# A change to a kernel

A Trainium2 kernel in raw Bass. Each change is traced through the code before it is run; then its result is given, and at the end why.

## The inputs

From the reference program:

~~~python
kernel_name = 'mk_conv_attn_hybrid_d2_conv_nchw768_r4_b6fe8a'
~~~

The reference program's inputs, by name, type and shape:

~~~text
x: float32 [4, 192, 16, 16]
L0_conv_w1: float32 [2, 8, 24, 24]
L0_conv_b1: float32 [2, 8, 24]
L0_conv_w2: float32 [2, 8, 24, 24]
L0_conv_b2: float32 [2, 8, 24]
L1_attn_w_qkv: float32 [192, 576]
L1_attn_b_qkv: float32 [576]
L1_attn_w_proj: float32 [192, 192]
L1_attn_b_proj: float32 [192]
L1_ffn_w_gate: float32 [192, 16]
L1_ffn_expert_bias: float32 [16]
L1_ffn_wg: float32 [16, 192, 384]
L1_ffn_wu: float32 [16, 192, 384]
L1_ffn_wd: float32 [16, 384, 192]
L1_ffn_swg: float32 [192, 384]
L1_ffn_swu: float32 [192, 384]
L1_ffn_swd: float32 [384, 192]
~~~

## The kernel

This version passes the check below. Parts that the changes do not touch are left out, as marked.

~~~python
from contextlib import ExitStack
import numpy as np
import concourse.bass as bass
from concourse import mybir
F32 = mybir.dt.float32
BF16 = mybir.dt.bfloat16
F16 = mybir.dt.float16
F32R = mybir.dt.float32r
I32 = mybir.dt.int32
U32 = mybir.dt.uint32
ALU = mybir.AluOpType
ACT = mybir.ActivationFunctionType
AX = mybir.AxisListType
B, C, H, W = 4, 192, 16, 16
N = H * W
TOK = B * N
# ... lines 17 to 20 left out
MA = 80
# ... lines 22 to 34 left out
E, TOPK, FF = 16, 2, 384
FC = FF // 128
TILE = 128
HALF = TILE // 2
HALVES_MAX = (TOK * TOPK + E * (HALF - 1)) // HALF
TILES = (HALVES_MAX + 1) // 2 // 2 * 2 + 1
SURE = TOK * TOPK // TILE
PAIRS = (TILES - 1) // 2
# ... lines 43 to 45 left out
GU = 2 * FF + FF
# ... lines 47 to 97 left out
    before = (p[:, None] < p[None, :]) * 1.0
# ... lines 99 to 103 left out
F_IDENT = F_INV + 3 * N
F_IOTA = F_IDENT + 128
# ... lines 106 to 109 left out
def program(nc, a, out):
    ctx = ExitStack()
    with ctx:
# ... lines 113 to 116 left out
        xhat_rows = nc.dram_tensor("xhat_rows", [TOK, C], F32).ap()
        pair_rows = nc.dram_tensor("pair_rows", [TOK * TOPK + TILE, C], F32).ap()
# ... lines 119 to 121 left out
        ident = table(F_IDENT, F_IOTA)
# ... lines 123 to 126 left out
        before, ones, upto = cb[:, 0:128], cb[:, 128:256], cb[0:E, 256:256 + E]
# ... lines 128 to 137 left out
        at = [0]
        def carve(cols, start=None):
            at[0] = (at[0] if start is None else start) + cols
            assert at[0] <= MAIN, at[0]
            return main[:, at[0] - cols:at[0]]
# ... lines 143 to 149 left out
        assert at[0] <= (E - LATE) * GU
# ... lines 151 to 156 left out
        assert at[0] == E * GU
        wgate = sb("wgate", [128, 3, E])
        carve(0, E * GU + 4 * (GU + DN) + 4 * TILE - 40 * N)
        assert at[0] >= (E - LATE) * GU
# ... lines 161 to 165 left out
        x_base = at[0]
        assert x_base == E * GU + 4 * (GU + DN) + 4 * TILE
# ... lines 168 to 172 left out
        after_xT = at[0]
# ... lines 174 to 177 left out
        after_o = at[0]
# ... lines 179 to 193 left out
        xhat_start = at[0]
        xhat = carve(NT * C).rearrange("p (t c) -> p t c", t=NT)
        after_xhat = at[0]
# ... lines 197 to 202 left out
        assert at[0] <= after_o
        is_part = carve(NT * TOPK * 64, after_o).bitcast(F16).rearrange("p (s q) -> p s q", s=NT * TOPK)
        assert at[0] <= xhat_start
# ... lines 206 to 208 left out
        slot_token = carve(32).bitcast(I32)
        slot_pair = carve(32).bitcast(U32)
        expert_i = carve(64).bitcast(I32)
        used_i = carve(2).bitcast(I32)
# ... lines 213 to 219 left out
        top_i = carve(NT * 8).bitcast(U32).rearrange("p (t k) -> p t k", t=NT)
        top_f = carve(NT * TOPK).rearrange("p (t k) -> p t k", t=NT)
        temporary = at[0]
# ... lines 223 to 232 left out
        padded = carve(64).bitcast(BF16)
        ended = carve(32).bitcast(BF16)
        is_tile = carve(NT * TOPK * 16).bitcast(F16).rearrange("p (s q) -> p s q", s=NT * TOPK)
        id_tile = carve(NT * TOPK * 16).bitcast(F16).rearrange("p (s q) -> p s q", s=NT * TOPK)
# ... lines 237 to 250 stand in the diff
            queue.dma_start(y_back[:, t].rearrange("p k c -> p (k c)"),
                            pair_rows[TOPK * TILE * t:TOPK * TILE * (t + 1), :].rearrange("(p k) c -> p (k c)", k=TOPK)).then_inc(back[t], 16)
        def store_half(queue, k):
            queue.dma_start(out[B - 1].rearrange("(k p) h w -> k p (h w)", k=2)[k], out_T[0:CH, B - 1, k]).then_inc(S["stored"], 16)
        gu_e = lambda e: main[:, bass.ds(e * GU, GU)]
        dn_e = lambda e: down_all[:, bass.ds(e * DN, DN)]
        grid = ctx.enter_context(nc.psum_tensor("grid", [128, QUAD, 512], F32))
        bank = [grid[:, i, :] for i in range(QUAD)] + [ctx.enter_context(nc.psum_tensor(f"bank{i}", [128, 512], F32)) for i in range(QUAD, 8)]
# ... lines 259 to 262 left out
        xT_done xT_ready v_bias_ready v_bias_done out_bias_ready first_done first_ready odd_rows_set dense_done dense_ready v_done v_ready smax_done smax_ready rT_done shift_ready
        st_done exp_ready pv_done by_query_ready recip_ready den_ready norm_ready proj_done attn_ready
        stats2 mv2 refined std2 rstd2 xhat2_ready xhat2_last xhat2_stored x2T_done x2T_ready
# ... lines 266 to 272 stand in the diff
        gathered = [sem(f"gathered{p}") for p in range(2)]
        y_stored = [sem(f"y_stored{p}") for p in range(2)]
# ... lines 275 to 292 stand in the diff
        def shared_down_bank(u):
            return bank[(3, 1, 7, 6)[u]]
        def outT_bank(b, k=0):
# ... lines 296 to 309 left out
        def score_banks(n):
            i = 2 if n == SPAN - 2 else 0
            return slice(i, i + 2)
# ... lines 313 to 318 left out
        def wait_spread(engine, m):
            p = (m - 1) // 2
            copies = sum(len(dense_copies(c)) for c in range(p % 2, p + 1, 2))
            engine.wait_ge(spread_qk[p % 2], 16 * copies)
        def dense_copies(p):
            quads = dense_quads(p)
            slot = quads[0] % (2 * QUADS)
            together = [slice(0, 2)] if len(quads) == 2 and slot + 1 < 2 * QUADS else [slice(f, f + 1) for f in range(len(quads))]
# ... lines 327 to 339 left out
        def load_blocks(queue, dst, src, sem, k):
            i, o = slice(BLK * k, BLK * k + BLK), slice(BLK * k, BLK * k + BLK)
            im = slice(IM + BLK * k, IM + BLK * k + BLK)
# ... lines 343 to 347 left out
        def _(sp):
# ... lines 349 to 360 left out
            for rows, m, start in ((slice(0, 128), 0, 0), (slice(0, 128), 1, C - 128), (slice(64, 128), 2, 128), (slice(0, 64), 2, 0)):
                for part in range(2):
                    sp.dma_start(w_d[rows, m, :, part, :], a["w_qkv"][start:start + rows.stop - rows.start, part * C:(part + 1) * C]
# ... lines 364 to 376 left out
            sp.dma_start(shared_gu[:, 0:FF], a["swg"][0:128, :]).then_inc(S["ld_shared"], 16)
            sp.dma_start(shared_gu[:, FF:2 * FF], a["swu"][C - 128:C, :]).then_inc(S["ld_shared"], 16)
            sp.dma_start(shared_gu[64:128, 2 * FF:], a["swg"][128:C, :]).then_inc(S["ld_shared"], 16)
            sp.dma_start(shared_gu[0:64, 2 * FF:], a["swu"][0:C - 128, :]).then_inc(S["ld_shared"], 16)
# ... lines 381 to 383 left out
            def load_gate_up(start, end):
                for cols, rows, src, source_rows in ((slice(0, FF), slice(0, 128), "wg", slice(0, 128)),
                                                     (slice(FF, 2 * FF), slice(0, 128), "wu", slice(C - 128, C)),
                                                     (slice(2 * FF, GU), slice(64, 128), "wg", slice(128, C)),
                                                     (slice(2 * FF, GU), slice(0, 64), "wu", slice(0, C - 128))):
                    sp.dma_start(gu_all[rows, start:end, cols],
# ... lines 390 to 431 left out
        def _(pool):
# ... lines 433 to 457 left out
            nc.gpsimd.tensor_scalar(first_slot_h, iota[:, 0:32], float(TILE), None, ALU.mult).then_inc(S["tables_ready"], 1)
            nc.gpsimd.tensor_copy(pair_id_h, pair_id).then_inc(S["tables_ready"], 1)
            def store_rows(t):
                pool.dma_start(xhat_rows[128 * t:128 * t + 128, :], xhat2[:, t, :]).then_inc(S["xhat2_stored"], 16)
# ... lines 462 to 466 left out
            for b in range(B - 1):
                tiles = slice(2 * b, 2 * b + 2)
# ... lines 469 to 483 left out
            for i, t in enumerate(LAST):
                pool.wait_ge(S["xhat2_last"], i + 1)
                store_rows(t)
# ... lines 487 to 529 stand in the diff
                nc.gpsimd.tensor_tensor(y_back[:, t, 0, :], y_back[:, t, 0, :], tok_b[:, t, :], ALU.add).then_inc(S["own_ready"], 1)
        @block.scalar
        def _(act):
            for b in (0, 2):
# ... lines 534 to 540 left out
            for b in range(B):
                act.wait_ge(S["spec_done"], 2 * b + 1)
                act.activation(spec[:, 0:2, b * MODES:(b + 1) * MODES],
                               bank[2 * b][:, 0:2 * MODES].rearrange("p (q m) -> p q m", q=2), ACT.Copy).then_inc(S["spec_act"], 1)
# ... lines 545 to 561 left out
            def token_major(s):
# ... lines 563 to 566 left out
                act.activation(dst, src, ACT.Copy).then_inc(S["tok_ready"], 1)
# ... lines 568 to 570 left out
            def xT_rows(b):
                act.wait_ge(S["xT_done"], b + 1)
                act.activation(xT[:, b, :, :], bank[4 + b][:, :].rearrange("p (k n) -> p k n", k=2), ACT.Copy).then_inc(S["xT_ready"], 1)
            def first_queries_keys():
                act.wait_ge(S["ld_bias"], 16 * 8)
                act.wait_ge(S["first_done"], 1)
                for part, src in enumerate((bank[4], bank[7])):
                    act.activation(qk_sb[:, 0, part], src[:, 0:N], ACT.Identity, bias=first_bias[:, part:part + 1]).then_inc(S["first_ready"], 1)
            def dense_rows(p):
# ... lines 580 to 582 left out
                for form, m in enumerate(dense_quads(p)):
                    j = m % QUADS
                    act.activation(dense[:, p % 2, form, :], dense_bank(p, form), ACT.Identity, bias=dense_bias[:, j:j + 1]).then_inc(S["dense_ready"], 1)
            def values(b):
# ... lines 587 to 591 left out
                for h in range(2):
                    act.activation(v_sb[:, b % 2, h, :, 0:HD], value_bank(b, h).rearrange("p (h d) -> p h d", d=HD), ACT.Copy).then_inc(S["v_ready"], 1)
            def tokens_for_experts(b):
                act.wait_ge(S["x2T_done"], b + 1)
                if b == B - 1:
                    for h in range(2):
                        act.wait_ge(S["x2T_done"], b + h + 1)
                        act.activation(x2T[:, b, :, 128 * h:128 * h + 128], last_x2T_bank(h)[:, 0:256].rearrange("p (k n) -> p k n", k=2), ACT.Copy).then_inc(S["x2T_ready"], 1)
                    return
                act.activation(x2T[:, b, :, :], x2T_bank(b)[:, :].rearrange("p (k n) -> p k n", k=2), ACT.Copy).then_inc(S["x2T_ready"], 1)
# ... lines 602 to 641 left out
            act.activation(warm_silu, eps_col, ACT.Silu)
            tokens_for_experts(3)
            shared_silu(0)
            act.wait_ge(S["gap_ready"], 1)
# ... lines 646 to 656 stand in the diff
                if not (isinstance(t, int) and t < 2):
                    act.wait_ge(S["down_done"], t - 1)
                for h in range(2):
                    act.activation(w_dn[:, p, h, :], dn_e(expert(t, h)), ACT.Copy).then_inc(S["w_dn_ready"], 1)
            def gate(t, p):
                act.wait_ge(S["gate_up_done"], t + 1)
# ... lines 663 to 696 stand in the diff
                act.activation(y_back[:, t, 0, :], y_back[:, t, 0, :], ACT.Copy, scale=weight[:, t, 0:1]).then_inc(S["share_ready"], 1)
            shared_silu(FC)
            act.wait_ge(S["scattered"], 1)
            for t in range(1, NT, 2):
# ... lines 701 to 707 left out
            for b in range(B - 1):
                act.wait_ge(S["outT_done"], b + 1)
                act.activation(out_T[0:CH, b, :, :], outT_bank(b)[0:CH, :].rearrange("p (k n) -> p k n", k=2), ACT.Copy).then_inc(S["outT_ready"], 1)
            act.wait_ge(S["outT_done"], B)
            act.activation(out_T[0:CH, B - 1, 0, :], outT_bank(B - 1)[0:CH, 0:N], ACT.Copy).then_inc(S["outT_ready"], 1)
# ... lines 713 to 715 left out
        def _(dve):
# ... lines 717 to 719 left out
            def fold(b):
                dve.wait_ge(ld_pix[b], 16)
                for y, op in enumerate((ALU.add, ALU.subtract)):
# ... lines 723 to 739 left out
            for u, (v, dst) in enumerate(spectrum_units()):
# ... lines 741 to 747 left out
            for rows, m, part in ((slice(0, 128), 0, 0), (slice(0, 128), 1, 1), (slice(64, 128), 2, 0), (slice(0, 64), 2, 1)):
                vec.tensor_copy(w_first[rows, m, :].rearrange("p (x t) -> p x t", t=2)[:, :, 0],
                                w_d[rows, m, 0, part, :]).then_inc(S["w_spread"], 1)
# ... lines 751 to 786 left out
            def step(instruction):
                steps[0] += 1
                instruction.then_inc(S["route"], 1)
                dve.wait_ge(S["route"], steps[0])
# ... lines 791 to 799 left out
            def top_two(part):
                tiles = LOGIT_PARTS[part]
                sl = slice(tiles.start, tiles.stop)
# ... lines 803 to 809 left out
                step(vec.tensor_copy(top_f[:, sl], top_i[:, sl, 0:TOPK]))
                step(vec.tensor_tensor(chosen[:, sl], iota[:, 0:E].unsqueeze(1).unsqueeze(1).broadcast_to([128, len(tiles), TOPK, E]),
# ... lines 812 to 838 left out
            for half in range(2):
                statistics(HALVES[half], "stats_ready", "mv_ready", lambda t: dve.wait_ge(S["tok_ready"], 2 * (t // 4) + t % 2 + 1))
                if half == 0:
                    add_input(2)
                normal(HALVES[half], xhat, half, "std_ready", "rstd_ready", "xhat_ready")
                if half == 0:
# ... lines 845 to 892 left out
            step(vec.tensor_scalar(over[0:E, :], bank[4][0:E, 256:384], HALF / 2 - 0.5, ROUND * HALF, ALU.add, ALU.add))
            vec.tensor_scalar(padded[0:E, :], over[0:E, :], ROUND * HALF, None, ALU.subtract).then_inc(S["padded_ready"], 1)
            dve.wait_ge(S["base_done"], 1)
            step(vec.tensor_tensor(at_slot, chosen, bank[5][:, 0:NT * E].rearrange("p (t e) -> p t e", t=NT)
                                   .unsqueeze(2).broadcast_to([128, NT, TOPK, E]), ALU.mult))
            step(vec.reduce_sum(slot_f.rearrange("p (t k) -> p t k", t=NT), at_slot, AX.X))
            step(vec.tensor_scalar(slot_round, slot_f, 0.5 - TILE / 2, ROUND * TILE, ALU.add, ALU.add))
            put(vec.tensor_scalar(base_h, slot_round, ROUND * TILE, None, ALU.subtract))
            put(vec.scalar_tensor_tensor(part_h, slot_round, ROUND * TILE, slot_f, ALU.subtract, ALU.subtract))
            dve.wait_ge(S["route"], steps[0] - 1)
            pairs = NT * TOPK
            dve.wait_ge(S["tables_ready"], 3)
            step(vec.tensor_tensor(is_tile, first_slot_h.unsqueeze(1).broadcast_to([128, pairs, 32]),
                                   base_h.unsqueeze(2).broadcast_to([128, pairs, 32]), ALU.is_equal))
            vec.tensor_tensor(id_tile, is_tile, pair_id_h.unsqueeze(2).broadcast_to([128, pairs, 32]), ALU.mult).then_inc(S["id_tile_ready"], 1)
            dve.wait_ge(S["route"], steps[0])
            vec.tensor_tensor(is_part, iota_h.unsqueeze(1).broadcast_to([128, pairs, 128]),
                              part_h.unsqueeze(2).broadcast_to([128, pairs, 128]), ALU.is_equal).then_inc(S["is_part_ready"], 1)
# ... lines 911 to 917 left out
            vec.tensor_scalar(slot_token, pair_i, 1, None, ALU.logical_shift_right).then_inc(S["slot_token_ready"], 1)
            dve.wait_ge(S["experts_done"], 1)
            vec.tensor_scalar(expert_i[0:1, :], bank[4][0:1, 448:512], float(E - 1), None, ALU.min).then_inc(S["expert_ready"], 1)
# ... lines 921 to 928 left out
            vec.tensor_copy(used_i[0:1, 0:1], tile_used[0:1, 0:1]).then_inc(S["used_ready"], 1)
            dve.wait_ge(S["used_ready"], 3)
            vec.tensor_scalar(used_i[0:1, 1:2], used_i[0:1, 0:1], 1, None, ALU.logical_shift_right).then_inc(S["expert_ready"], 1)
            def hidden_rows(t, p):
                dve.wait_ge(S["silu_ready"], t + 1)
                dve.wait_ge(S["gate_up_done"], t + 1)
# ... lines 935 to 976 stand in the diff
                    dve.wait_ge(S["own_ready"], t + 1)
                dve.wait_ge(S["share_ready"], t + 1)
                vec.scalar_tensor_tensor(y_back[:, t, 1, :], y_back[:, t, 1, :], weight[:, t, 1:2], y_back[:, t, 0, :], ALU.mult, ALU.add).then_inc(S["mixed"], 1)
# ... lines 980 to 992 left out
        def _(pe):
            mm, tr = nc.tensor.matmul, nc.tensor.transpose
            pe.wait_ge(S["idle_set"], 1)
            for _ in range(IDLE):
                mm(bank[2 * B - 1][:, 0:512], idle_rows[:, 0:128], idle_rows, start=True, stop=True)
            pe.wait_ge(S["ld_fwd"], 16)
            pe.wait_ge(S["zeroed"], 4)
            for u in range(2 * B):
                b = u // 2
                for y in range(2):
                    if u % 2 == 0:
                        pe.wait_ge(S["folded_ready"], 2 * b + y + 1)
                    for q in range(2):
                        col = y * C + (2 * (u % 2) + q) * GC
                        at_mode = q * MODES + y * (MODES // 2)
                        for r in range(2):
                            last = mm(bank[u][IM * r:IM * r + IM, at_mode:at_mode + MODES // 2], folded[:, b, col:col + IM],
# ... lines 1010 to 1012 left out
            for v in range(2 * GROUPS):
# ... lines 1014 to 1020 left out
                mm(bank[4 + v % 4][:, 0:2 * MODES], w1[:, q, :, :], spec[:, q, bp * 2 * MODES:(bp + 1) * 2 * MODES],
# ... lines 1022 to 1025 left out
            for u, (dst, _) in enumerate(spectrum_units()):
# ... lines 1027 to 1030 left out
                for q in range(GROUPS):
                    if k < 2:
                        m = (2 * pair + k) * MODES
                        last = mm(dst[:, 2 * q * GC:2 * (q + 1) * GC], hid[:, q, m:m + MA], w2[:, q, :, :], start=True, stop=True)
                    else:
                        for bb in range(2):
                            m = (2 * pair + bb) * MODES + MA
                            for r in range(2):
                                last = mm(dst[IM * r:IM * r + MB, bb * C + q * GC:bb * C + (q + 1) * GC], hid[:, q, m:m + MB],
# ... lines 1040 to 1042 left out
            def inverse(z, blocks=range(2)):
# ... lines 1044 to 1047 left out
                for j in blocks:
                    for k in range(3):
                        for bb in range(2):
                            b, rows = 2 * pair + bb, slice(0, 128 if k == 1 else MA)
                            y = y_high[:, b, :] if k == 1 else y_low[0:MA, b, :, k // 2, :]
                            last = mm(bank[4 + z][64 * bb:64 * bb + 64, j * C:(j + 1) * C], inv[rows, k, (2 * jj + j) * 64:(2 * jj + j) * 64 + 64],
# ... lines 1054 to 1056 left out
            def token_major(s):
# ... lines 1058 to 1061 left out
                for i in range(3):
                    if s == 3 and i == 0:
                        pe.wait_ge(S["out_bias_ready"], 1)
                    last = tr(bank[s][:, 128 * i:128 * i + 128], img[:, pair, 256 * i + 128 * h:256 * i + 128 * h + 128], ident)
                last.then_inc(S["tok_done"], 1)
            def xhat_T(b):
# ... lines 1068 to 1071 left out
                for k in range(2):
                    for h in range(2):
                        last = tr(bank[4 + b][:, 256 * k + 128 * h:256 * k + 128 * h + 128], xhat[:, 2 * b + h, k * (C - 128):k * (C - 128) + 128], ident)
                last.then_inc(S["xT_done"], 1)
            def project_first():
# ... lines 1077 to 1080 left out
                for part in range(2):
                    mm(dst[part], w_first[:, part, :], xT[:, 0, part, :], start=True, stop=False)
                for part in range(2):
                    rows = slice(64 - 64 * part, 128 - 64 * part)
                    last = mm(dst[part], w_first[rows, 2, :], xT[rows, 0, 1 - part, :], start=False, stop=True)
# ... lines 1086 to 1092 left out
            def project_pair(p):
# ... lines 1094 to 1102 left out
                for form, m in enumerate(quads):
                    if form and attended[0]:
                        pe.wait_ge(S["norm_ready"], attended[0])
                    mm(dense_bank(p, form), w_d[:, form, m % QUADS].rearrange("p s n -> p (s n)"), xT[:, m // QUADS, form, :], start=True, stop=False)
                for form, m in enumerate(quads):
                    rows = slice(64 - 64 * form, 128 - 64 * form)
# ... lines 1109 to 1111 left out
            def project_v(b):
# ... lines 1113 to 1123 left out
                for h in range(2):
                    rows = slice(64 - 64 * h, 128 - 64 * h)
# ... lines 1126 to 1134 left out
            def pair_for_max(n, qh):
# ... lines 1136 to 1145 left out
                for h in range(2):
                    if qh == 0 and 2 * n + h >= 5:
                        pe.wait_ge(S["smax_ready"], 2 * n + h - 2)
                    rows = slice(64 * pair + 32 * h, 64 * pair + 32 * h + 32)
# ... lines 1150 to 1165 left out
            def pair_scores(n, kh):
# ... lines 1167 to 1175 left out
                for h in range(2):
                    rows = slice(64 * pair + 32 * h, 64 * pair + 32 * h + 32)
# ... lines 1178 to 1309 left out
            def shared_gate_up(u, images=range(2), phases=range(2)):
                half, f = u // FC, u % FC
                cols = slice(N * images.start, N * images.stop)
                batch = slice(2 * half + images.start, 2 * half + images.stop)
                if 0 in phases:
                    for m in range(2):
                        mm(bank[shared_banks(u)[m]][:, cols], shared_gu[:, m * FF + 128 * f:m * FF + 128 * f + 128],
                           x2T[:, batch, m, :], start=True, stop=False)
                if 1 in phases:
                    for m in range(2):
                        rows = slice(64 - 64 * m, 128 - 64 * m)
                        last = mm(bank[shared_banks(u)[m]][:, cols], shared_gu[rows, 2 * FF + 128 * f:2 * FF + 128 * f + 128],
                                  x2T[rows, batch, 1 - m, :], start=False, stop=True)
                        if images.stop == 2:
                            last.then_inc(S["su_done" if m else "sg_done"], 1)
            def shared_down(u, parts=range(FC)):
                for f in parts:
                    for h in range(2):
                        t = 2 * u + h
                        last = mm(shared_down_bank(u)[:, h * C:(h + 1) * C], hid_s[:, f, 128 * (t % 4):128 * (t % 4) + 128],
# ... lines 1330 to 1332 left out
            def count(tiles):
                pe.wait_ge(S["member_ready"], tiles.stop // 2)
                for t in tiles:
                    last = mm(bank[4][0:E, 256:384], member[:, t, :], ones, start=(t == 0), stop=(t == NT - 1))
                if tiles.stop == NT:
                    last.then_inc(S["count_done"], 1)
            def rank_all():
                rank = bank[5][:, 0:NT * E].rearrange("p (t e) -> p t e", t=NT)
                mm(rank, before, member, start=True, stop=False, skip_group_check=True)
                for t in range(NT - 1):
                    mm(rank[:, t + 1:, :], ones, member[:, t:t + 1, :].broadcast_to([128, NT - 1 - t, E]),
                       start=False, stop=False, skip_group_check=True)
            def base():
                pe.wait_ge(S["padded_ready"], 1)
                rank = bank[5][:, 0:NT * E].rearrange("p (t e) -> p t e", t=NT)
                mm(rank, padded[0:E, :], before[0:E, 0:E].unsqueeze(1).broadcast_to([E, NT, E]), start=False, stop=True,
                   skip_group_check=True).then_inc(S["base_done"], 1)
                mm(bank[4][0:E, 384:448], upto, padded[0:E, 0:64], start=True, stop=True).then_inc(S["end_done"], 1)
            def slot_tokens():
                pe.wait_ge(S["is_part_ready"], 1)
                pe.wait_ge(S["id_tile_ready"], 1)
                for s in range(NT * TOPK):
                    last = mm(bank[5][:, 128:160], is_part[:, s, :], id_tile[:, s, :], start=(s == 0), stop=(s == NT * TOPK - 1))
                last.then_inc(S["inv_done"], 1)
            def keep_busy(n):
                for _ in range(n):
                    mm(bank[0][:, 0:512].rearrange("p (a n) -> p a n", a=4), ones, ones.unsqueeze(1).broadcast_to([128, 4, 128]), start=True, stop=True)
            def tile_experts():
                pe.wait_ge(S["ended_ready"], 1)
                mm(bank[4][0:1, 448:512], ones[0:E, 0:1], ended[0:E, :], start=True, stop=True).then_inc(S["experts_done"], 1)
            pe.wait_ge(S["ld_shared"], 5 * 16)
            pe.wait_ge(S["ld_attn"], 9 * 16)
            first, second = range(0, 1), range(1, 2)
# ... lines 1366 to 1369 left out
            shared_gate_up(0, first)
# ... lines 1371 to 1382 left out
            shared_gate_up(2, first)
# ... lines 1384 to 1388 left out
            for u in range(NT // 4):
                shared_down(u, low)
            pe.wait_ge(S["ld_gu"], LD_GU)
# ... lines 1392 to 1405 stand in the diff
                    pe.wait_ge(S["shared_ready"], 2)
                pe.wait_ge(S["w_gu_ready"], 2 * t + 1)
                if not (isinstance(t, int) and t < 2):
                    pe.wait_ge(S["silu_ready"], t - 1)
# ... lines 1410 to 1465 stand in the diff
            shared_gate_up(FC + 1)
            pe.wait_ge(S["hid_s_ready"], FC + 1)
            shared_gate_up(FC + 2)
            def out_columns(b, rows_of, begins, ends):
                for k in range(2):
                    for h in range(2):
                        last = mm(outT_bank(b, k)[0:CH, 256 * k + 128 * h:256 * k + 128 * h + 128], rows_of(2 * b + h)[:, k * CH:(k + 1) * CH], ident,
# ... lines 1473 to 1502 left out
~~~

## The check

Each version is built for the chip and then run in the instruction-level simulator with its race detector on. The run must end, and the outputs must be finite and agree with the reference within bounds. A version can fail by a data race, a semaphore race, a deadlock, NaN or inf, wrong values, a read of memory that it has not written, or a refusal by the build. The simulator fills memory that was never written with NaN and refuses most reads of bytes that still belong to an earlier tile.

## Change 1, to the kernel above

~~~diff
--- before.py
+++ after.py
@@ -237,14 +237,16 @@
         assert at[0] <= MAIN - 4 * C
         xg = carve(2 * C, x_base + B * 2 * N).rearrange("p (s c) -> p s c", s=2)
         silu = carve(2 * FF).rearrange("p (s f) -> p s f", s=2)
-        hiddenT = carve(FF)
+        hiddenT_even = carve(FF)
         y_out = carve(2 * C).rearrange("p (s c) -> p s c", s=2)
         assert at[0] <= after_xT
         hidden = carve(2 * FF, temporary).rearrange("p (s f) -> p s f", s=2)
         w_gu = carve(2 * 2 * GU, E * GU).rearrange("p (s h f) -> p s h f", s=2, h=2)
         w_dn = carve(2 * 2 * DN).rearrange("p (s h f) -> p s h f", s=2, h=2)
-        xgT = carve(2 * 2 * TILE).rearrange("p (s k n) -> p s k n", s=2, k=2)
+        hiddenT = [hiddenT_even, carve(FF)]
         assert at[0] <= x_base
+        xgT = carve(2 * 2 * 2 * TILE, after_o).rearrange("p (g s k n) -> p g s k n", g=2, s=2, k=2)
+        assert at[0] <= xhat_start
         y_back = carve(NT * TOPK * C, 0).rearrange("p (t k c) -> p t k c", t=NT, k=TOPK)
         out_T = carve(B * 2 * N).rearrange("p (b k n) -> p b k n", b=B, k=2)
         def read_back(queue, t):
@@ -266,7 +268,7 @@
         logits_done gap_ready other_ready route member_ready tables_ready rank_done count_done base_done end_done inv_done
         padded_ready ended_ready is_part_ready id_tile_ready experts_done expert_ready used_ready loop_act loop_dve pair_ready slot_pair_ready scattered slot_token_ready
         sg_done su_done silu_s_ready hid_s_ready shared_done shared_ready
-        xg_done xgT_ready w_gu_ready w_gu_first w_dn_ready gate_up_done silu_ready hidden_ready hT_done hT_ready down_done y_out_ready
+        xg_done xgT_ready w_gu_ready w_rest_ready w_gu_first gate_up_begun gathered_first w_dn_ready gate_up_done silu_ready hidden_ready hT_done hT_ready down_done y_out_ready
         share_ready own_ready mixed outT_done outT_ready last_half_ready stored""".split()
         S = {n: sem(n) for n in names}
         ld_pix = [sem(f"ld_pix{b}") for b in range(B)]
@@ -275,18 +277,17 @@
         back = [sem(f"back{i}") for i in range(NT)]
         spread_qk = [sem(f"spread_qk{i}") for i in range(2)]
         block = ctx.enter_context(nc.Block())
-        def loop_pairs(engine, step):
+        def loop_rounds(engine, round):
+            round(1)
+            round(2)
+            engine.wait_ge(S["expert_ready"], 2)
+            with engine.Fori(2, SURE // 4 + 1) as i:
+                round(2 * i - 1, 1)
+                round(2 * i, 0)
             pairs = engine.value_load(used_i[0:1, 1:2], min_val=SURE // 2, max_val=TILES // 2)
-            with engine.Fori(1, SURE // 2) as i:
-                step(2 * i, 0, i)
-                step(2 * i + 1, 1, i)
-            def further(i):
-                with engine.If(pairs > i):
-                    step(2 * i, 0, i)
-                    step(2 * i + 1, 1, i)
-                    if i + 1 < PAIRS:
-                        further(i + 1)
-            further(SURE // 2)
+            for j in range(SURE // 2 + 1, PAIRS + 1):
+                with engine.If(pairs > j - 1):
+                    round(j)
             return pairs
         def shared_banks(u):
             return ((2, 3), (0, 1), (6, 7), (1, 3), (0, 2), (1, 3))[u]
@@ -487,43 +488,50 @@
             pool.wait_ge(S["xhat2_stored"], 16 * NT)
             pool.wait_ge(S["slot_token_ready"], 1)
             def gather(t):
-                if t >= 2:
-                    pool.wait_ge(S["xg_done"], t - 1)
-                pool.indirect_dma_start(xg[:, t % 2, :], None, xhat_rows,
-                                        bass.IndirectOffsetOnAxis(ap=slot_token[:, t:t + 1].bitcast(U32), axis=0)).then_inc(gathered[t % 2], 16)
+                if t >= 3:
+                    pool.wait_ge(S["xg_done"], (t - 1) // 2 + 1)
+                rows = xg[:, t % 2, :] if t else y_out[:, 1, :]
+                pool.indirect_dma_start(rows, None, xhat_rows,
+                                        bass.IndirectOffsetOnAxis(ap=slot_token[:, t:t + 1].bitcast(U32), axis=0)).then_inc(gathered[t % 2] if t else S["gathered_first"], 16)
+            def gather_pair(j):
+                for t in range(2 * j - 1, 2 * j + 1):
+                    if 2 * j < TILES:
+                        gather(t)
             def scatter(t):
-                pool.wait_ge(S["y_out_ready"], t + 1)
+                pool.wait_ge(S["y_out_ready"], (t + 1) // 2 + 1)
                 if t:
                     pool.wait_ge(y_stored[(t - 1) % 2], 16 * ((t - 1) // 2 + 1))
                 pool.indirect_dma_start(pair_rows, bass.IndirectOffsetOnAxis(ap=slot_pair[:, t:t + 1], axis=0),
                                         y_out[:, t % 2, :], None).then_inc(y_stored[t % 2], 16)
-            for t in range(4):
-                gather(t)
+            def scatter_pair(j):
+                for t in range(max(2 * j - 1, 0), 2 * j + 1):
+                    scatter(t)
+            gather(0)
+            gather_pair(1)
+            gather_pair(2)
             pool.wait_ge(S["slot_pair_ready"], 1)
-            for t in range(SURE - 1):
-                gather(t + 4)
-                scatter(t)
+            for j in range(1, SURE // 2):
+                gather_pair(j + 2)
+                scatter_pair(j - 1)
             pool.wait_ge(S["expert_ready"], 2)
-            used = pool.value_load(used_i[0:1, 0:1], min_val=SURE, max_val=TILES)
-            def last_pair(t):
-                scatter(t)
-                scatter(t + 1)
-                pool.wait_ge(y_stored[(t + 1) % 2], 16 * ((t + 1) // 2 + 1))
+            pairs = pool.value_load(used_i[0:1, 1:2], min_val=SURE // 2, max_val=TILES // 2)
+            def last_pairs(j):
+                scatter_pair(j - 1)
+                scatter_pair(j)
+                pool.wait_ge(y_stored[0], 16 * (j + 1))
                 pool.sem_inc(S["scattered"], 1)
-            for t in range(SURE - 1, TILES - 2, 2):
-                with pool.If(used > t + 2):
-                    for tt in (t, t + 1):
-                        if tt + 4 < TILES:
-                            gather(tt + 4)
-                        scatter(tt)
+            for j in range(SURE // 2, PAIRS):
+                with pool.If(pairs > j):
+                    gather_pair(j + 2)
+                    scatter_pair(j - 1)
                 with pool.Else():
-                    if t < SURE:
-                        last_pair(t)
+                    if j == SURE // 2:
+                        last_pairs(j)
                     else:
-                        with pool.If(used > t):
-                            last_pair(t)
-            with pool.If(used > TILES - 2):
-                last_pair(TILES - 2)
+                        with pool.If(pairs > j - 1):
+                            last_pairs(j)
+            with pool.If(pairs > PAIRS - 1):
+                last_pairs(PAIRS)
             pool.wait_ge(S["shared_ready"], 2)
             for t in range(NT // 2):
                 pool.wait_ge(S["share_ready"], t + 1)
@@ -646,11 +654,12 @@
             act.activation(small[:, 1, :], small[:, 0, :], ACT.Exp).then_inc(S["other_ready"], 1)
             shared_silu(1)
             shared_silu(2)
-            def columns(t, p):
-                act.wait_ge(S["xg_done"], t + 1)
-                if not (isinstance(t, int) and t < 2):
-                    act.wait_ge(S["gate_up_done"], t - 1)
-                act.activation(xgT[:, p], bank[5][:, 0:256].rearrange("p (k n) -> p k n", k=2), ACT.Copy).then_inc(S["xgT_ready"], 1)
+            def columns(j, g):
+                act.wait_ge(S["xg_done"], j + 1)
+                if not (isinstance(j, int) and j < 2):
+                    act.wait_ge(S["gate_up_done"], 2 * j - 3)
+                sides = slice(0, 1 if isinstance(j, int) and j == 0 else 2)
+                act.activation(xgT[:, g, sides], bank[5][:, 0:512].rearrange("p (s k n) -> p s k n", s=2, k=2)[:, sides], ACT.Copy).then_inc(S["xgT_ready"], 1)
             def expert(t, h):
                 return act.value_load(expert_i[0:1, bass.ds(2 * t + h, 1)], min_val=0, max_val=E - 1)
             def down_weights(t, p):
@@ -663,34 +672,34 @@
                 if not (isinstance(t, int) and t < 2):
                     act.wait_ge(S["hidden_ready"], t - 1)
                 act.activation(silu[:, p, :], bank[p][:, 0:FF], ACT.Silu).then_inc(S["silu_ready"], 1)
-            def hidden_columns(t):
+            def hidden_columns(t, p, last=False):
                 act.wait_ge(S["hT_done"], t + 1)
-                if not (isinstance(t, int) and t < 1):
-                    act.wait_ge(S["down_done"], t)
-                act.activation(hiddenT, bank[4][:, 0:FF], ACT.Copy).then_inc(S["hT_ready"], 1)
-            def step(t, p):
-                ahead = not (isinstance(t, int) and t + 2 >= TILES)
-                hidden_columns(t)
-                if ahead:
-                    columns(t + 2, p)
-                if not (isinstance(t, int) and t + 1 >= TILES):
-                    gate(t + 1, 1 - p)
-                if ahead:
-                    down_weights(t + 2, p)
+                if not last and not (isinstance(t, int) and t < 2):
+                    act.wait_ge(S["down_done"], t - 1)
+                act.activation(hiddenT[p], bank[(4, 7)[p]][:, 0:FF], ACT.Copy).then_inc(S["hT_ready"], 1)
+            def round(j, g=None):
+                g = j % 2 if g is None else g
+                if not (isinstance(j, int) and j == 1):
+                    hidden_columns(2 * j - 3, 1)
+                hidden_columns(2 * j - 2, 0)
+                if not (isinstance(j, int) and j == PAIRS):
+                    columns(j + 1, 1 - g)
+                gate(2 * j - 1, 1)
+                gate(2 * j, 0)
+                down_weights(2 * j - 1, 1)
+                down_weights(2 * j, 0)
             act.wait_ge(S["ld_gu"], LD_GU)
             act.wait_ge(S["ld_dn"], LD_DN)
             act.wait_ge(S["pv_done"], 3 * B)
             act.wait_ge(S["expert_ready"], 1)
             act.activation(w_gu[:, 0, 1, :], gu_e(expert(0, 1)), ACT.Copy).then_inc(S["w_gu_first"], 1)
             columns(0, 0)
+            down_weights(0, 0)
             columns(1, 1)
-            down_weights(0, 0)
             gate(0, 0)
-            down_weights(1, 1)
-            step(0, 0)
-            step(1, 1)
-            act.wait_ge(S["expert_ready"], 2)
-            hidden_columns(2 * loop_pairs(act, lambda t, p, half: step(t, p)))
+            pairs = loop_rounds(act, round)
+            hidden_columns(2 * pairs - 1, 1, True)
+            hidden_columns(2 * pairs, 0, True)
             act.activation(ended_act, eps_col, ACT.Copy).then_inc(S["loop_act"], 1)
             def first_share(t):
                 act.wait_ge(back[t], 16)
@@ -935,42 +944,56 @@
                 if not (isinstance(t, int) and t < 2):
                     dve.wait_ge(S["hT_done"], t - 1)
                 vec.tensor_tensor(hidden[:, p, :], silu[:, p, :], bank[2 + p][:, 0:FF], ALU.mult).then_inc(S["hidden_ready"], 1)
-            def down_rows(t, p, half):
-                dve.wait_ge(S["down_done"], t + 1)
-                if not (isinstance(t, int) and t < 2):
-                    dve.wait_ge(y_stored[p], 16 * half)
-                vec.tensor_copy(y_out[:, p, :], bank[6][:, 0:C]).then_inc(S["y_out_ready"], 1)
+            def down_rows(j):
+                dve.wait_ge(S["down_done"], 2 * j + 1)
+                if isinstance(j, int) and j == 0:
+                    vec.tensor_copy(y_out[:, 0, :], bank[6][:, 0:C]).then_inc(S["y_out_ready"], 1)
+                    return
+                dve.wait_ge(y_stored[0], 16 * j)
+                vec.tensor_copy(y_out, bank[6][:, 0:2 * C].rearrange("p (s c) -> p s c", s=2)).then_inc(S["y_out_ready"], 1)
             def expert(t, h):
                 return dve.value_load(expert_i[0:1, bass.ds(2 * t + h, 1)], min_val=0, max_val=E - 1)
-            def gate_up_weights(t, p, halves=range(2)):
+            def first_weights(t, p, halves=range(2)):
+                experts = [expert(t, h) for h in halves]
+                if not (isinstance(t, int) and t < 2):
+                    dve.wait_ge(S["gate_up_begun"], t - 1)
+                for h, e in zip(halves, experts):
+                    vec.tensor_copy(w_gu[:, p, h, 0:2 * FF], gu_e(e)[:, 0:2 * FF]).then_inc(S["w_gu_ready"], 1)
+            def rest_weights(t, p, halves=range(2)):
+                experts = [expert(t, h) for h in halves]
                 if not (isinstance(t, int) and t < 2):
                     dve.wait_ge(S["gate_up_done"], t - 1)
-                for h in halves:
-                    vec.tensor_copy(w_gu[:, p, h, :], gu_e(expert(t, h))).then_inc(S["w_gu_ready"], 1)
-            def expert_step(t, p, half):
-                if not (isinstance(t, int) and t + 2 >= TILES):
-                    gate_up_weights(t + 2, p)
-                if not (isinstance(t, int) and t + 1 >= TILES):
-                    hidden_rows(t + 1, 1 - p)
-                down_rows(t, p, half)
+                for h, e in zip(halves, experts):
+                    vec.tensor_copy(w_gu[:, p, h, 2 * FF:], gu_e(e)[:, 2 * FF:]).then_inc(S["w_rest_ready"], 1)
+            def round(j, g=None):
+                more = not (isinstance(j, int) and j == PAIRS)
+                if more:
+                    first_weights(2 * j + 1, 1)
+                    first_weights(2 * j + 2, 0)
+                hidden_rows(2 * j - 1, 1)
+                hidden_rows(2 * j, 0)
+                if more:
+                    rest_weights(2 * j + 1, 1)
+                    rest_weights(2 * j + 2, 0)
+                down_rows(j - 1)
             dve.wait_ge(S["expert_ready"], 1)
             dve.wait_ge(S["ld_gu"], LD_GU)
             dve.wait_ge(S["ld_dn"], LD_DN)
-            gate_up_weights(0, 0, [0])
+            first_weights(0, 0, [0])
+            rest_weights(0, 0, [0])
             shared_hidden(2)
             dve.wait_ge(S["other_ready"], 1)
             step(vec.tensor_scalar(small[:, 2, :], small[:, 1, :], 1.0, None, ALU.add))
             step(vec.reciprocal(weight[:, :, 0], small[:, 2, :]))
             put(vec.tensor_tensor(weight[:, :, 1], small[:, 1, :], weight[:, :, 0], ALU.mult))
-            gate_up_weights(1, 1)
+            first_weights(1, 1)
+            rest_weights(1, 1)
             for u in range(NT // 4):
                 shared_rows(u)
+            first_weights(2, 0)
             hidden_rows(0, 0)
-            expert_step(0, 0, 0)
-            expert_step(1, 1, 0)
-            dve.wait_ge(S["expert_ready"], 2)
-            pairs = loop_pairs(dve, expert_step)
-            down_rows(2 * pairs, 0, pairs)
+            rest_weights(2, 0)
+            down_rows(loop_rounds(dve, round))
             vec.memset(ended_dve, 0.0).then_inc(S["loop_dve"], 1)
             def mix(t):
                 if t < NT // 2:
@@ -1392,14 +1415,21 @@
             pe.wait_ge(S["ld_dn"], LD_DN)
             pe.wait_ge(S["expert_ready"], 1)
             pe.wait_ge(S["slot_pair_ready"], 1)
-            def tokens_T(t, p, half):
-                pe.wait_ge(gathered[p], 16 * half + 16)
-                if not (isinstance(t, int) and t < 1):
-                    pe.wait_ge(S["xgT_ready"], t)
-                tr(bank[5][:, 0:128], xg[:, p, 0:128], ident)
-                tr(bank[5][:, 128:256], xg[:, p, C - 128:C], ident).then_inc(S["xg_done"], 1)
-            def gate_up_low(t, p):
-                pe.wait_ge(S["xgT_ready"], t + 1)
+            def tokens_T(j):
+                if isinstance(j, int) and j == 0:
+                    pe.wait_ge(S["gathered_first"], 16)
+                    sources = [y_out[:, 1, :]]
+                else:
+                    for p in range(2):
+                        pe.wait_ge(gathered[p], 16 * j)
+                    pe.wait_ge(S["xgT_ready"], j)
+                    sources = [xg[:, p, :] for p in range(2)]
+                for p, rows in enumerate(sources):
+                    for k in range(2):
+                        last = tr(bank[5][:, 256 * p + 128 * k:256 * p + 128 * k + 128], rows[:, k * (C - 128):k * (C - 128) + 128], ident)
+                last.then_inc(S["xg_done"], 1)
+            def gate_up_low(t, p, j, g):
+                pe.wait_ge(S["xgT_ready"], j + 1)
                 if isinstance(t, int) and t < 1:
                     pe.wait_ge(S["w_gu_first"], 1)
                 elif isinstance(t, int) and t < 2:
@@ -1410,56 +1440,63 @@
                     pe.wait_ge(S["hidden_ready"], t - 1)
                 for m in range(2):
                     for h in range(2):
-                        mm(bank[2 * m + p][HALF * h:HALF * h + HALF, 0:FF], xgT[:, p, m, HALF * h:HALF * h + HALF],
-                           w_gu[:, p, h, m * FF:(m + 1) * FF], start=True, stop=False)
-            def gate_up_tail(p):
+                        last = mm(bank[2 * m + p][HALF * h:HALF * h + HALF, 0:FF], xgT[:, g, p, m, HALF * h:HALF * h + HALF],
+                                  w_gu[:, p, h, m * FF:(m + 1) * FF], start=True, stop=False)
+                last.then_inc(S["gate_up_begun"], 1)
+            def gate_up_tail(p, g):
                 for m in range(2):
                     rows = slice(64 - 64 * m, 128 - 64 * m)
                     for h in range(2):
-                        last = mm(bank[2 * m + p][HALF * h:HALF * h + HALF, 0:FF], xgT[rows, p, 1 - m, HALF * h:HALF * h + HALF],
+                        last = mm(bank[2 * m + p][HALF * h:HALF * h + HALF, 0:FF], xgT[rows, g, p, 1 - m, HALF * h:HALF * h + HALF],
                                   w_gu[rows, p, h, 2 * FF:], start=False, stop=True)
                 last.then_inc(S["gate_up_done"], 1)
-            def hidden_T(t, p):
+            def hidden_T(t, p, last=False):
                 pe.wait_ge(S["hidden_ready"], t + 1)
-                if not (isinstance(t, int) and t < 1):
-                    pe.wait_ge(S["hT_ready"], t)
+                if not last and not (isinstance(t, int) and t < 2):
+                    pe.wait_ge(S["hT_ready"], t - 1)
                 for f in range(FC):
-                    last = tr(bank[4][:, 128 * f:128 * f + 128], hidden[:, p, 128 * f:128 * f + 128], ident)
+                    last = tr(bank[(4, 7)[p]][:, 128 * f:128 * f + 128], hidden[:, p, 128 * f:128 * f + 128], ident)
                 last.then_inc(S["hT_done"], 1)
-            def down(t, p):
+            def down(t, p, j):
                 pe.wait_ge(S["hT_ready"], t + 1)
                 pe.wait_ge(S["w_dn_ready"], 2 * t + 2)
-                if not (isinstance(t, int) and t < 1):
-                    pe.wait_ge(S["y_out_ready"], t)
+                if not (isinstance(j, int) and j < 1):
+                    pe.wait_ge(S["y_out_ready"], j)
                 for f in range(FC):
                     for h in range(2):
-                        last = mm(bank[6][HALF * h:HALF * h + HALF, 0:C], hiddenT[:, 128 * f + HALF * h:128 * f + HALF * h + HALF],
+                        last = mm(bank[6][HALF * h:HALF * h + HALF, C * p:C * p + C], hiddenT[p][:, 128 * f + HALF * h:128 * f + HALF * h + HALF],
                                   w_dn[:, p, h, f * C:(f + 1) * C], start=(f == 0), stop=(f == FC - 1))
                 last.then_inc(S["down_done"], 1)
-            def step(t, p, half):
-                more = not (isinstance(t, int) and t + 1 >= TILES)
-                if more:
-                    gate_up_low(t + 1, 1 - p)
-                hidden_T(t, p)
-                if not (isinstance(t, int) and t + 2 >= TILES):
-                    tokens_T(t + 2, p, half + 1)
-                if more:
-                    gate_up_tail(1 - p)
-                down(t, p)
-            tokens_T(0, 0, 0)
+            def round(j, g=None):
+                g = j % 2 if g is None else g
+                first = isinstance(j, int) and j == 1
+                gate_up_low(2 * j - 1, 1, j, g)
+                gate_up_low(2 * j, 0, j, g)
+                pe.wait_ge(S["w_rest_ready"], 4 * j + 1)
+                if not first:
+                    hidden_T(2 * j - 3, 1)
+                hidden_T(2 * j - 2, 0)
+                if not (isinstance(j, int) and j == PAIRS):
+                    tokens_T(j + 1)
+                gate_up_tail(1, g)
+                gate_up_tail(0, g)
+                if not first:
+                    down(2 * j - 3, 1, j - 1)
+                down(2 * j - 2, 0, j - 1)
+            tokens_T(0)
             pe.wait_ge(S["hid_s_ready"], FC)
             for u in range(NT // 4):
                 shared_down(u, high)
-            tokens_T(1, 1, 0)
-            gate_up_low(0, 0)
-            gate_up_tail(0)
-            step(0, 0, 0)
-            step(1, 1, 0)
-            pe.wait_ge(S["expert_ready"], 2)
-            pairs = loop_pairs(pe, step)
-            hidden_T(2 * pairs, 0)
+            gate_up_low(0, 0, 0, 0)
+            tokens_T(1)
+            pe.wait_ge(S["w_rest_ready"], 1)
+            gate_up_tail(0, 0)
+            pairs = loop_rounds(pe, round)
+            hidden_T(2 * pairs - 1, 1, True)
+            hidden_T(2 * pairs, 0, True)
             shared_gate_up(FC, phases=range(0, 1))
-            down(2 * pairs, 0)
+            down(2 * pairs - 1, 1, pairs)
+            down(2 * pairs, 0, pairs)
             shared_gate_up(FC, phases=range(1, 2))
             pe.wait_ge(S["loop_act"], 1)
             pe.wait_ge(S["loop_dve"], 1)
~~~

### Trace

1. Hunks, in order.
 - Buffers: `hiddenT` becomes a list of two. Its even half keeps the old place, and its odd half takes the old `xgT` place. `xgT` moves to `after_o` and doubles to `[g, s, k, n]`.
 - Semaphores: `w_rest_ready`, `gate_up_begun` and `gathered_first` are new.
 - `loop_pairs` becomes `loop_rounds`, with sequential Ifs.
 - Pool: tile 0 is gathered into `y_out[:, 1, :]`, and gathers and scatters go by pair.
 - ACT: `columns` takes a pair, `hidden_columns` alternates banks 4 and 7, `round` replaces `step`.
 - DVE: weight copies split into first and rest, and `down_rows` copies a pair.
 - PE: `tokens_T` fills 512 columns of bank 5, `down` uses both column halves of bank 6, `round` replaces `step`.

2. Constants. HALVES_MAX = 3056 // 64 = 47, TILES = 25, SURE = 16, PAIRS = 12. The register `pairs` lies in 8..12. Rounds 1 and 2 are static. `Fori(2, 5)` gives i = 2, 3, 4, so rounds 3 to 8, odd with g = 1 and even with g = 0. The static rounds 9 to 12 run under `pairs > j - 1`, with g = j % 2. Rounds 1..pairs therefore cover the gate/up matmuls of tiles 1..2·pairs, and those of tile 0 come before.

3. Space. Old `xgT` was 512 columns, and the odd `hiddenT` is 384, so `assert at[0] <= x_base` holds. New `xgT` is 2·2·2·128 = 1024 columns at `after_o`. `is_part` is NT·TOPK·64 = 1024 columns at the same start, with the same assertion. Is `is_part` still being read when `xgT` is written? `slot_tokens` reads it on PE. `columns(0)` waits `xg_done`, raised by a later PE transpose, and the Trainium skill's TensorE page says matmuls complete in program order. Any older tenant of those columns was already overwritten by `is_part`.

4. `y_out[:, 1, :]` as a gather target. The address of `y_out` is unchanged, inside the stretch ending at `after_xT` that also holds `xg`. The gather waits `slot_token_ready`, which follows routing and hence the attention projections. The omitted carves there cannot be checked, but `xg` in the same stretch is written at the same moment. PE waits `gathered_first >= 16`. The next writer is `down_rows(1)`, behind `down_done >= 3`, later on PE than `tokens_T(0)`.

5. Gathers. t = 1 and 2 are the first users of slots 1 and 0. t = 3 waits `xg_done >= 2`, and so does t = 4: `tokens_T(1)` finished with tiles 1 and 2. t = 5 waits 3. `tokens_T(j)` waits 16·j on both `gathered` semaphores. Slot 0 counts tiles 2, 4, ..., and slot 1 counts 1, 3, ..., so each gives j transfers. Can two transfers be in flight on one semaphore? No: gather t + 2 waits for the transposes, which waited for gather t.

6. Scatter counts. `(t + 1) // 2 + 1` gives 1, 2, 2, 3, 3 for t = 0..4, and `down_rows(j)` makes the count j + 1. `down_rows(j)` waits only `y_stored[0] >= 16 * j`: is slot 1 free? Scatter 2j−2 is issued only after `y_stored[1] >= 16 * (j - 1)`, which covers odd tiles through 2j−3. Pool's program order plus that wait closes it. `last_pairs` uses the same chain.

7. Pool's ends. Static gathers reach pair 9, and static scatters pair 6. With pairs = 8, the Else branch scatters 7 and 8, and PE round 8's `tokens_T(9)` has its gather. With 9: j = 8 gathers 10 and scatters 7, then j = 9 takes Else and scatters 8 and 9. With 12: j = 11 gathers nothing (26 < 25 is false) and scatters 10, then `last_pairs(12)` does 11 and 12. Round 12 skips `tokens_T(13)` on PE and `columns(13)` on ACT. Counts agree.

8. Weights. `first_weights` counts 1 after tile 0, 3 after tile 1, 5 after tile 2, and PE's low part waits 2t + 1. `w_rest_ready` is likewise 2t + 1, and round j waits 4j + 1, covering tile 2j. Half 1 of tile 0 comes whole from ACT under `w_gu_first`. Overwrites: the first part waits `gate_up_begun >= t - 1`, so low(t−2) has finished; the rest waits `gate_up_done >= t - 1`. Both ranges are safe.

9. Activations. Round j writes `columns(j + 1, 1 - g)`. `columns(j)` waits `gate_up_done >= 2j - 3`, the tail of tile 2j−4, last user of that g. Bank 5 is rewritten by `tokens_T(j)` only after `xgT_ready >= j`. `tokens_T(0)` fills 256 columns, and `sides` limits the first copy to them. The index s is the tile parity on both sides.

10. Bank 7 is new in the loop. Earlier `shared_gate_up(2)` used banks 6 and 7, read by `shared_silu(2)` and `shared_hidden(2)`. `hidden_T(1, 1)` waits `hidden_ready >= 2`, after both reads. The later shared work that could reuse bank 7 follows `loop_act`, raised after the final hidden columns.

11. The `last=True` skips. `hidden_T(2·pairs−1)` needs `hT_ready >= 2·pairs−2`; PE's own `down(2·pairs−2)` already waited 2·pairs−1. `hidden_columns` with last needs `down_done >= 2·pairs−1` at most; ACT's `down_weights(2·pairs)` waited exactly that. The skipped waits were redundant.

12. Bank 6. `down(2j−1, 1)` completes its columns C..2C before `down(2j, 0)` starts. The PSUM page says a start clears bits, not data, so the finished half survives. The pair copy reads 384 columns behind `down_done >= 2j + 1`. The next `down` waits `y_out_ready >= j`.

13. Deadlock, round 1. PE low(1) needs `w_gu_ready` 3, `shared_ready` 2 and `xgT_ready` 2. DVE gives the first two without needing round 1, and ACT's `columns(1)` needs `tokens_T(1)`, issued before. low(2) needs `hidden_ready` 1; DVE reaches `hidden_rows(0)` after `first_weights(2)`, which needs only low(0). Then `w_rest_ready` 5 follows. `down(0)` needs `w_dn_ready` 2, given by the early `down_weights(0, 0)`.

14. Middle round j. DVE's `first_weights(2j + 2)` needs low(2j), which needs tile 2j−2's `hidden_ready`, from round j−1. `hidden_rows(2j−1)` needs `hidden_T(2j−3)`, ahead of PE's tails. ACT's `down_weights(2j)` needs PE's `down(2j−2)`, whose `hT_ready` ACT raised earlier that round. Pool's gather of pair j + 2 needs `tokens_T(j + 1)` of round j, fed by Pool's preceding trip. Every edge points backward.

15. Operands. Transposes and matmuls write at most 512 columns of one bank. `w_gu` and `xgT` row slices share start partitions 0 or 64. Look-ahead expert indices stay below 64. Any use of the name `round` in omitted lines cannot be judged.

16. No fault was found. The riskiest new access is the single `y_stored[0]` wait before writing both `y_out` slots, closed by `pool.wait_ge(y_stored[(t - 1) % 2], ...)`. What remains is hidden aliasing in omitted carves. The forecast is a pass.

Verdict before the run: it passes the check (chance of passing: 84 in 100).

### Result

The version passed the check.

## Why change 1 passed

A near version failed with a semaphore race:

~~~text
SemaphoreRace: PE (I-4756) waits for semaphore $228 gathered0 >= 16, which can be met by Pool (I-316) (incremented it to 16) and also by Pool (I-322) (incremented it to 32): on hardware the wait may pass after either.
~~~

From that version to this one (the hunks that bear on the fault; 9 others are left out):

~~~diff
--- before.py
+++ after.py
@@ -269,5 +269,5 @@
         padded_ready ended_ready is_part_ready id_tile_ready experts_done expert_ready used_ready loop_act loop_dve pair_ready slot_pair_ready scattered slot_token_ready
         sg_done su_done silu_s_ready hid_s_ready shared_done shared_ready
-        xg_done xgT_ready w_gu_ready w_rest_ready w_gu_first gate_up_begun w_dn_ready gate_up_done silu_ready hidden_ready hT_done hT_ready down_done y_out_ready
+        xg_done xgT_ready w_gu_ready w_rest_ready w_gu_first gate_up_begun gathered_first w_dn_ready gate_up_done silu_ready hidden_ready hT_done hT_ready down_done y_out_ready
         share_ready own_ready mixed outT_done outT_ready last_half_ready stored""".split()
         S = {n: sem(n) for n in names}
@@ -493,5 +493,5 @@
                 rows = xg[:, t % 2, :] if t else y_out[:, 1, :]
                 pool.indirect_dma_start(rows, None, xhat_rows,
-                                        bass.IndirectOffsetOnAxis(ap=slot_token[:, t:t + 1].bitcast(U32), axis=0)).then_inc(gathered[t % 2], 16)
+                                        bass.IndirectOffsetOnAxis(ap=slot_token[:, t:t + 1].bitcast(U32), axis=0)).then_inc(gathered[t % 2] if t else S["gathered_first"], 16)
             def gather_pair(j):
                 for t in range(2 * j - 1, 2 * j + 1):
@@ -1417,9 +1417,10 @@
             pe.wait_ge(S["slot_pair_ready"], 1)
             def tokens_T(j):
-                pe.wait_ge(gathered[0], 16 * j + 16)
                 if isinstance(j, int) and j == 0:
+                    pe.wait_ge(S["gathered_first"], 16)
                     sources = [y_out[:, 1, :]]
                 else:
-                    pe.wait_ge(gathered[1], 16 * j)
+                    for p in range(2):
+                        pe.wait_ge(gathered[p], 16 * j)
                     pe.wait_ge(S["xgT_ready"], j)
                     sources = [xg[:, p, :] for p in range(2)]
~~~

The place most likely to break is tile 0's gather. `gather` waits on `xg_done` only when `t >= 3`, so tiles 0, 1 and 2 are issued with no wait between them. In the near version tiles 0 and 2 both counted on `gathered[0]`, and PE's first wait was `pe.wait_ge(gathered[0], 16 * j + 16)` with j = 0, which is 16.

The message says that wait can be met by Pool (I-316), which made the count 16, or by Pool (I-322), which made it 32. `gathered[t % 2]` counts the even tiles there, so the first two increments are tiles 0 and 2. The Trainium skill's DMA page gives the rule: a DMA's engines finish independently, so two DMAs in flight on one semaphore can fill a count before either has fully landed.

Here `then_inc(gathered[t % 2] if t else S["gathered_first"], 16)` gives tile 0 its own semaphore, and `tokens_T(0)` waits on that one. `gathered[0]` then counts tiles 2, 4 and so on. Tile 4 waits `xg_done` >= 2, raised by `tokens_T(1)`, which has already waited for `gathered[0]` >= 16, so each value has a single source. `gathered[1]` runs the same way with tiles 1 and 3. The near version's harm on a chip was not run.

The trace in hindsight. The forecast was right. Step 5 decided it: one transfer in flight per `gathered` semaphore; step 4 has the separate `gathered_first` wait.

Step 12 is false in "completes its columns C..2C before `down(2j, 0)` starts": by the TensorE and PSUM pages one matmul's drain overlaps the next one's fill, and what holds is that PSUM writes land in issue order. Its conclusion stands. Its last sentence is one short under its own j: the copy of pair j raises `y_out_ready` to j + 1, and the next `down`, of pair j + 1, waits for j + 1.

Step 16 ranks the `y_stored[0]` wait as riskiest; step 6's count for it is right (16·j covers the even tiles 0 to 2j−2, and Pool's wait before each scatter covers the odd ones).

Steps 4 and 16 left hidden carves open and step 15 the name `round`; the pass settles these for the simulator.

To carry over. When a DMA is added or regrouped onto an existing semaphore, check that the previous DMA on that semaphore has been waited for before the next is issued; two transfers issued with no wait between them need separate semaphores even when their destinations differ, unless every wait is for the total of them all, as in `pe.wait_ge(S["ld_shared"], 5 * 16)`.
